# A change to a kernel

A Trainium2 kernel in raw Bass. Each change is traced through the code before it is run; then its result is given, and at the end why.

## The inputs

The reference program's inputs, by name, type and shape:

~~~text
x: float32 [10000, 1024]
src: int32 [5000]
dst: int32 [5000]
L0_gnn_rms_w: float32 [1024]
L0_gnn_W_down: float32 [1024, 256]
L0_gnn_Wl: float32 [256, 256]
L0_gnn_Wr: float32 [256, 256]
L0_gnn_att: float32 [4, 64]
L0_gnn_W_up: float32 [256, 1024]
L0_ffn_w1: float32 [64, 1024]
L0_ffn_b1: float32 [64]
L0_ffn_w2: float32 [1024, 64]
L0_ffn_b2: float32 [1024]
L1_gnn_W: float32 [1024, 1024]
L1_gnn_b: float32 [1024]
L1_ffn_w_gate: int32 [48, 1024]
L1_ffn_w_up: int32 [48, 1024]
L1_ffn_w_down: int32 [1024, 48]
~~~

## The kernel

This version passes the check below. Parts that the changes do not touch are left out, as marked.

~~~python
from contextlib import ExitStack
import concourse.bass as bass
# ... lines 3 to 8 stand in the diff
AX = mybir.AxisListType
RMAX = bass.bass_isa.ReduceOp.absmax
P = 128
N, D, E = 10000, 1024, 5000
HID, HEADS, FFN1, FFN2 = 256, 4, 64, 48
HD = HID // HEADS
KT = D // P
TPB = 4
BLK = TPB * P
NB = -(-N // BLK)
NP = NB * BLK
NT = NP // P
ET = -(-E // P)
EP = ET * P
UPROW = 64
LN_EPS, RMS_EPS, DEN_EPS = 1e-5, 1e-6, 1e-16
SLOPE, QP, MIN_RANGE = 0.2, 127.0, 1e-6
# ... lines 26 to 31 stand in the diff
        self.eng, self.sem, self.base, self.n = eng, sem, base, 0
    def link(self, ins):
        self.n += 1
        ins.then_inc(self.sem, 1)
        self.eng.wait_ge(self.sem, self.base + self.n)
def rsqrt_rest(nc, ch, var, sd, r, tmp):
    ch.link(nc.vector.reciprocal(r, sd))
    ch.link(nc.vector.tensor_tensor(tmp, r, r, ALU.mult))
    ch.link(nc.vector.tensor_tensor(tmp, tmp, var, ALU.mult))
    ch.link(nc.vector.tensor_scalar(tmp, tmp, -0.5, 1.5, ALU.mult, ALU.add))
    ch.link(nc.vector.tensor_tensor(r, r, tmp, ALU.mult))
def build(nc, x, xT, src_row, dst_row, src_col, dst_col, rms_w, W_down, Wl, Wr, att, W_up,
          w1T, b1, w2T, b2, gcnT, gcn_b, w_gateT, w_upT, w_downT, ident_in, out):
    T = nc.dram_tensor("node_rows", [NP, 2 * HID], FP32).ap()
    X1 = nc.dram_tensor("x1_rows", [NP, D], FP32).ap()
    X3 = nc.dram_tensor("x3_rows", [NP, D], FP32).ap()
    HP = nc.dram_tensor("h_rows", [NP, D], FP32).ap()
    DIS_D = nc.dram_tensor("dis_rows", [NP, 1], FP32).ap()
    by_src = [nc.dram_tensor(f"by_src_{n}", [EP, 1], FP32).ap() for n in ("src", "dst")]
    by_dst = [nc.dram_tensor(f"by_dst_{n}", [EP, 1], FP32).ap() for n in ("dst", "src")]
    T_half = T.rearrange("n (h c) -> (n h) c", h=2)
    keep = ExitStack()
    n_sem = [0]
    def maker(ctx):
        def sb(name, shape, dt=FP32):
            return ctx.enter_context(nc.sbuf_tensor(name, shape, dt))
        def ps(name, shape, dt=FP32):
            return ctx.enter_context(nc.psum_tensor(name, shape, dt))
        def sem(name):
            n_sem[0] += 1
            return ctx.enter_context(nc.semaphore(name))
        return sb, ps, sem
    def rows(ap, i, b, width):
        return ap[bass.ds(i * (2 * BLK) + b * BLK, BLK), 0:width].rearrange("(j p) d -> p j d", p=P)
    with keep:
        sbk, _, _ = maker(keep)
        ident = sbk("ident", [P, P])
        identb = sbk("identb", [P, P], BF16)
        dis = sbk("dis", [P, NT])
        e127 = sbk("e127", [P, 1])
        scal = sbk("scal", [P, 16])
        w1q = sbk("w1q", [P, KT, FFN1], BF16)
        w2q = sbk("w2q", [FFN1 + 3, D], BF16)
        b1c = sbk("b1c", [FFN1, 2])
        with ExitStack() as ctx:
            sb, ps, sem = maker(ctx)
# ... lines 78 to 105 left out
            s_w = sem("small_weights")
            s_const = sem("constants")
            s_chain = sem("sort_dve_chain")
# ... lines 109 to 116 left out
            s_sd = sem("degree_sqrt")
# ... lines 118 to 123 left out
            with nc.Block() as block:
                @block.sync
                def _(sp):
                    for s in (s_shift, s_hist):
                        sp.sem_inc(s, LEAD)
# ... lines 129 to 131 left out
                    for dst, s in ((ident[:, :], ident_in), (w2[:, :], w2T), (b2r[:, 0, :], b2), (b1c[:, 0:1], b1)):
                        sp.dma_start(dst, s).then_inc(s_w, 16)
                    sp.dma_start(w1[:, :, :], w1T.rearrange("(k p) h -> p k h", p=P)).then_inc(s_w, 16)
                    sp.wait_ge(s_b2, 1)
                    for k in range(3):
                        sp.dma_start(w2q[FFN1 + k:FFN1 + k + 1, :], b2p[:, k, :]).then_inc(s_b2in, 16)
                    sp.wait_ge(s_b2in, 48)
                    sp.wait_ge(s_dis, 1)
                    with nc.allow_non_contiguous_dma(reason="one value of every node"):
                        sp.dma_start(DIS_D.rearrange("(t p) o -> p (t o)", p=P), dis[:, :]).then_inc(s_end, 16)
                    sp.wait_ge(s_end, 16)
                @block.gpsimd
                def _(pool):
# ... lines 145 to 166 left out
                def _(act):
                    act.wait_ge(s_key, 1)
                    with act.Fori(0, ET) as t:
                        act.wait_ge(s_shift, LEAD + t)
                        nc.scalar.activation(junk_act[:, :], key[1][:, :], ACT.Sign, bias=col[1][:, bass.ds(t, 1)],
                                             scale=-1.0, accum_out=count[1][:, bass.ds(t, 1)]).then_inc(s_sign, 1)
                    act.wait_ge(s_deg, 1)
                    nc.scalar.activation(deg[:, 1, :], deg[:, 0, :], ACT.Sqrt).then_inc(s_sd, 1)
                @block.vector
                def _(dve):
# ... lines 177 to 189 left out
                    nc.vector.tensor_reduce(wmax[0:FFN1, 1:2], w2[:, :], AX.X, ALU.max,
                                            apply_absolute_value=True).then_inc(s_wmax, 1)
# ... lines 192 to 242 left out
                def _(pe):
                    pe.wait_ge(s_const, 7)
                    nc.tensor.matmul(hist[:, :], zero[:, :], zero[:, 0:NT], start=True, stop=False)
                    with pe.Fori(0, ET // 2) as i:
                        for u in range(2):
                            pe.wait_ge(s_hot, i * 2 + u + 1)
                            nc.tensor.matmul(hist[:, :], one_lo[:, u, :], one_hi[:, u, :], start=False,
                                             stop=False).then_inc(s_hist, 1)
                    nc.tensor.matmul(hist[:, :], zero[:, :], zero[:, 0:NT], start=False, stop=True).then_inc(s_hist, 1)
# ... lines 252 to 258 left out
            xb = sb("xb", [P, 2, TPB, D])
            xdT = sb("xdT", [P, 2, 2, BLK])
            lr = sb("lr", [P, 2, TPB, 2 * HID])
            st = sb("st", [P, 2, TPB, 2, 6])
            mv = sb("mv", [P, 2, TPB, 2])
            small = sb("small", [P, 2, 4, TPB])
# ... lines 265 to 389 left out
        with ExitStack() as ctx:
# ... lines 391 to 426 left out
            with nc.Block() as block:
                @block.sync
                def _(sp):
                    for s in (s_lgt, s_lge, s_oe, s_res, s_o):
                        sp.sem_inc(s, LEAD)
                    sp.dma_start(KB[:, :], by_dst[0][:, 0].partition_broadcast(P)).then_inc(s_in, 16)
                    with nc.allow_non_contiguous_dma(reason="one value of every edge"):
                        sp.dma_start(cols[:, 0, :], by_dst[0].rearrange("(t p) o -> p (t o)", p=P)).then_inc(s_in, 16)
                        sp.dma_start(cols[:, 1, :], by_dst[1].rearrange("(t p) o -> p (t o)", p=P)).then_inc(s_in, 16)
                        sp.dma_start(cols[:, 2, 0:ET - 1], by_dst[0][1:EP - P + 1].rearrange(
                            "(t p) o -> p (t o)", p=P)).then_inc(s_in, 16)
                        sp.dma_start(cols[0:P - 1, 2, ET - 1:ET], by_dst[0][EP - P + 1:EP]).then_inc(s_in, 16)
                        sp.dma_start(cols[P - 1:P, 2, ET - 1:ET], by_dst[0][0:1]).then_inc(s_in, 16)
                    sp.dma_start(a_row[:, :], att.partition_broadcast(P)).then_inc(s_in, 16)
# ... lines 441 to 460 left out
                def _(act):
                    for k in range(2):
                        act.wait_ge(s_dif, k + 1)
                        nc.scalar.activation(lg[k][:, :], lg[k][:, :], ACT.Exp).then_inc(s_exp, 1)
                    with act.Fori(0, NE) as i:
                        for s in range(2):
                            act.wait_ge(s_o, LEAD + i * 2 + s + 1)
                            act.wait_ge(s_res, LEAD + i * 2 + s)
                            nc.scalar.activation(OS[:, s, :], p_o[:, s, 0:HID], ACT.Copy).then_inc(s_oe, 1)
                @block.vector
                def _(dve):
# ... lines 472 to 488 left out
                    base = ch.n
                    STEPS = 4
                    with dve.Fori(0, NE) as i:
                        for s in range(2):
# ... lines 493 to 508 left out
                            nc.vector.tensor_reduce(lgc[:, s, :], msg[:, s, :].rearrange("p (a c) -> p a c", c=HD),
                                                    AX.X, ALU.add).then_inc(s_lgc, 1)
# ... lines 511 to 524 left out
                    for k in range(2):
                        nc.vector.tensor_tensor(lg[k][:, :], lg[k][:, :], lg[2][:, :],
                                                ALU.subtract).then_inc(s_dif, 1)
# ... lines 528 to 533 left out
                    dve.sem_inc(s_sc, 1)
# ... lines 535 to 559 left out
                def _(pe):
                    with pe.Fori(0, NE) as i:
                        for s in range(2):
                            pe.wait_ge(s_lgc, i * 2 + s + 1)
                            pe.wait_ge(s_lge, LEAD + i)
                            for k in range(2):
                                last = nc.tensor.transpose(p_lg[:, k, s, :], lgc[:, s, k * HEADS:(k + 1) * HEADS],
                                                           ident[:, :])
                            last.then_inc(s_lgt, 1)
                    pe.wait_ge(s_sc, 1)
                    for t in range(ET):
                        for j, k in enumerate((0, 1, 3)):
                            last = nc.tensor.transpose(p_w[:, j, t * HEADS:(t + 1) * HEADS],
                                                       lg[k][:, t * P:(t + 1) * P], ident[0:HEADS, 0:HEADS])
                    last.then_inc(s_pt, 1)
                    with pe.Fori(0, NE) as i:
                        for s in range(2):
                            t = i * 2 + s
                            pe.wait_ge(s_v, t + 1)
                            nc.tensor.matmul(p_o[:, s, 0:HID], SM[:, s, 0, :],
                                             XS[:, bass.ds(t, 1), :].rearrange("p o c -> p (o c)"),
                                             start=True, stop=False)
                            pe.wait_ge(s_oe, LEAD + t)
                            nc.tensor.matmul(p_o[:, s, 0:HID], SM[:, s, 1, :], OS[:, 1 - s, :],
                                             start=False, stop=True).then_inc(s_o, 1)
        with ExitStack() as node_ctx:
            sbn, _, _ = maker(node_ctx)
            mean1 = sbn("mean1", [P, NT])
            r1 = sbn("r1", [P, NT])
# ... lines 589 to 600 stand in the diff
            gated(nc, maker(ctx), rows, X3, w_gateT, w_upT, w_downT, ident, out)
    return n_sem
def block_stats(nc, ch, xs, st, mv, small, s_var, s_sd, want, dve, x_ready=None):
    for j in range(TPB):
        if x_ready is not None:
            dve.wait_ge(*x_ready(j))
        for h in range(2):
            last = nc.vector.bn_stats(st[:, j, h, :], xs[:, j, h * 512:(h + 1) * 512])
    ch.link(last)
    nc.vector.memset(small[:, 4, :], 0.0)
    for j in range(TPB):
        last = nc.vector.bn_aggr(mv[:, j, :], st[:, j])
    ch.link(last)
    ch.link(nc.vector.tensor_scalar(small[:, 0, :], mv[:, :, 1], LN_EPS, None, ALU.add))
    dve.sem_inc(s_var, 1)
    ch.link(nc.vector.tensor_scalar(small[:, 3, :], mv[:, :, 0], -1.0, None, ALU.mult))
# ... lines 617 to 625 stand in the diff
    x1 = sb("x1_mix", [P, 2, TPB, D])
    gap = sb("gap", [P, 2, D])
    st = sb("st_mix", [P, TPB, 2, 6])
    mv = sb("mv_mix", [P, TPB, 2])
    small = sb("small_mix", [P, 5, TPB])
# ... lines 631 to 636 stand in the diff
    s_g_free = sem("g_used")
    s_x_free = sem("mix_x_used")
    s_t = sem("g_turned")
    s_te = sem("g_copied")
    s_p = sem("update_in_psum")
    s_x1 = sem("x1_ready")
    s_var = sem("mix_var")
    s_sd = sem("mix_sd")
    s_mean = sem("mix_mean")
    s_gap = sem("gap_ready")
    s_far = sem("gap_used")
    s_out = [sem(f"x1_stored{s}") for s in range(2)]
    with nc.Block() as block:
        @block.sync
        def _(sp):
# ... lines 652 to 657 stand in the diff
                    sp.wait_ge(s_g_free, b + 1)
# ... lines 659 to 664 stand in the diff
            pe.sem_inc(s_g_free, 2)
            with pe.Fori(0, NB // 2) as i:
                for s in range(2):
                    b = i * 2 + s
                    pe.wait_ge(s_g[s], i * 16 + 16)
                    pe.wait_ge(s_te, LEAD + b * 2)
                    for m in range(2):
                        for j in range(TPB):
                            last = nc.tensor.transpose(p_t[:, m, j * P:(j + 1) * P], g[:, s, j, m * P:(m + 1) * P],
                                                       ident[:, :])
                        last.then_inc(s_t, 1)
                    pe.wait_ge(s_te, LEAD + b * 2 + 2)
# ... lines 677 to 686 left out
        def _(act):
            with act.Fori(0, NB // 2) as i:
                for s in range(2):
                    b = i * 2 + s
                    for m in range(2):
                        act.wait_ge(s_t, b * 2 + m + 1)
                        nc.scalar.activation(gT[:, s, m, :], p_t[:, m, :], ACT.Copy).then_inc(s_te, 1)
                    act.sem_inc(s_g_free, 1)
                    act.wait_ge(s_x1, LEAD + b * TPB + TPB)
                    act.dma_start(rows(X1, i, s, D), x1[:, s]).then_inc(s_out[s], 16)
                    act.wait_ge(s_var, b + 1)
                    nc.scalar.activation(small[:, 1, :], small[:, 0, :], ACT.Sqrt).then_inc(s_sd, 1)
                    act.wait_ge(s_mean, b + 1)
                    for j in range(TPB):
                        t = b * TPB + j
                        act.wait_ge(s_far, LEAD + t - 1) if j > 1 else (act.wait_ge(s_far, LEAD + b * TPB) if j == 0 else None)
                        nc.scalar.activation(gap[:, j % 2, :], x1[:, s, j, :], ACT.Abs,
                                             bias=small[:, 3, j:j + 1]).then_inc(s_gap, 1)
            for s in range(2):
                act.wait_ge(s_out[s], LEAD + NB // 2 * 16)
# ... lines 707 to 717 stand in the diff
                        dve.wait_ge(s_p, b * TPB + j + 1)
                        nc.vector.tensor_tensor(x1[:, s, j, :], p_x[:, j % 2, :], xb[:, s, j, :],
                                                ALU.add).then_inc(s_x1, 1)
                    dve.wait_ge(s_x1, LEAD + b * TPB + TPB)
                    dve.sem_inc(s_x_free, 1)
                    block_stats(nc, ch, x1[:, s], st, mv, small, s_var, s_sd, b + 1, dve)
                    ch.link(nc.vector.tensor_copy(r1[:, bass.ds(b * TPB, TPB)], small[:, 2, :]))
                    ch.link(nc.vector.tensor_copy(mean1[:, bass.ds(b * TPB, TPB)], small[:, 3, :]))
                    dve.sem_inc(s_mean, 1)
                    for j in range(TPB):
                        dve.wait_ge(s_gap, b * TPB + j + 1)
                        nc.vector.tensor_reduce(far1[:, bass.ds(b * TPB + j, 1)], gap[:, j % 2, :], AX.X,
                                                ALU.max).then_inc(s_far, 1)
                    assert ch.n == STEPS, ch.n
def quant1(nc, made, rows, X1, identb, w1q, b1c, scal, mean1, r1, far1, hT, hmax):
    sb, ps, sem = made
# ... lines 734 to 736 left out
    xb = sb("xb_q", [P, 2, TPB, D])
    y = sb("y_q", [P, 2, D])
    yq = sb("yq", [P, 2, D], BF16)
    yT = sb("yT_q", [P, 2, KT, BLK], BF16)
    p_t = ps("p_t_q", [P, 2, D], BF16)
    p_h = ps("p_h_q", [P, 2, BLK])
    s_chain = sem("quant_chain")
# ... lines 744 to 746 left out
    s_x = [sem(f"q_x1_loaded{s}") for s in range(2)]
    s_x_free = sem("q_x1_used")
    s_y = sem("scaled")
    s_yq = sem("rounded")
    s_t = sem("q_turned")
    s_te = sem("q_copied")
    s_h = sem("h_in_psum")
    s_hg = sem("h_gelu")
    s_hmax = sem("h_max")
    with nc.Block() as block:
        @block.sync
        def _(sp):
            for s in (s_yq, s_te, s_t, s_hg):
                sp.sem_inc(s, LEAD)
            with sp.Fori(0, NB // 2) as i:
                for s in range(2):
                    sp.wait_ge(s_x_free, (i * 2 + s) * TPB + TPB)
                    sp.dma_start(xb[:, s], rows(X1, i, s, D)).then_inc(s_x[s], 16)
        @block.gpsimd
        def _(pool):
            pool.wait_ge(s_top, 1)
            nc.gpsimd.partition_all_reduce(top[:, :], top[:, :], P, RMAX).then_inc(s_topall, 1)
        @block.scalar
        def _(act):
            act.sem_inc(s_x_free, 2 * TPB)
            act.wait_ge(s_sc, 1)
            with act.Fori(0, NB // 2) as i:
                for s in range(2):
                    b = i * 2 + s
                    act.wait_ge(s_x[s], i * 16 + 16)
                    for j in range(TPB):
                        t = b * TPB + j
                        act.wait_ge(s_yq, LEAD + t)
                        nc.scalar.activation(y[:, j % 2, :], xb[:, s, j, :], ACT.Identity,
                                             bias=c[:, bass.ds(t, 1)], scale=a[:, bass.ds(t, 1)]).then_inc(s_y, 1)
                        if j > 0:
                            act.wait_ge(s_t, LEAD + t)
                            nc.scalar.activation(yT[:, s, :, (j - 1) * P:j * P],
                                                 p_t[:, (j - 1) % 2, :].rearrange("p (k n) -> p k n", k=KT),
                                                 ACT.Copy).then_inc(s_te, 1)
                    act.wait_ge(s_t, LEAD + b * TPB + TPB)
                    nc.scalar.activation(yT[:, s, :, 3 * P:4 * P], p_t[:, 1, :].rearrange("p (k n) -> p k n", k=KT),
                                         ACT.Copy).then_inc(s_te, 1)
                    act.wait_ge(s_y, b * TPB + TPB)
                    act.sem_inc(s_x_free, TPB)
                    act.wait_ge(s_h, b + 1)
                    nc.scalar.activation(hT[:, bass.ds(b * BLK, BLK)], p_h[0:FFN1, s, :], ACT.Gelu,
                                         bias=b1c[:, 1:2], scale=scal[0:FFN1, 5:6]).then_inc(s_hg, 1)
        @block.vector
        def _(dve):
            ch = Chain(dve, s_chain)
            ch.link(nc.vector.tensor_tensor(a[:, :], far1[:, :], r1[:, :], ALU.mult))
            nc.vector.tensor_reduce(top[:, :], a[:, :], AX.X, ALU.max).then_inc(s_top, 1)
# ... lines 800 to 807 left out
            dve.sem_inc(s_sc, 1)
            base = ch.n
            with dve.Fori(0, NB // 2) as i:
                for s in range(2):
                    b = i * 2 + s
                    for j in range(TPB):
                        t = b * TPB + j
                        ch = Chain(dve, s_chain, t + base)
                        dve.wait_ge(s_y, t + 1)
                        dve.wait_ge(s_t, LEAD + t)
                        ch.link(nc.vector.tensor_scalar(yq[:, j % 2, :], y[:, j % 2, :], MAGIC, -MAGIC, ALU.add, ALU.add))
                        dve.sem_inc(s_yq, 1)
                    dve.wait_ge(s_hg, LEAD + b + 1)
                    nc.vector.tensor_reduce(hmax[0:FFN1, bass.ds(b, 1)], hT[:, bass.ds(b * BLK, BLK)], AX.X, ALU.max,
                                            apply_absolute_value=True).then_inc(s_hmax, 1)
            dve.wait_ge(s_hmax, NB)
            nc.vector.tensor_reduce(hmax[0:FFN1, NB - 1:NB], hT[:, (NB - 1) * BLK:N], AX.X, ALU.max,
                                    apply_absolute_value=True)
        @block.tensor
        def _(pe):
            with pe.Fori(0, NB // 2) as i:
                for s in range(2):
                    b = i * 2 + s
                    for j in range(TPB):
                        t = b * TPB + j
                        pe.wait_ge(s_yq, LEAD + t + 1)
                        pe.wait_ge(s_te, LEAD + t)
                        for k in range(KT):
                            last = nc.tensor.transpose(p_t[:, j % 2, k * P:(k + 1) * P],
                                                       yq[:, j % 2, k * P:(k + 1) * P], identb[:, :])
                        last.then_inc(s_t, 1)
                    pe.wait_ge(s_te, LEAD + b * TPB + TPB)
                    pe.wait_ge(s_hg, LEAD + b)
                    for k in range(KT):
# ... lines 842 to 867 stand in the diff
    s_top = sem("hmax_ready")
# ... lines 869 to 876 stand in the diff
    s_sd = sem("c_sd")
# ... lines 878 to 903 stand in the diff
            pool.wait_ge(s_top, 1)
# ... lines 905 to 968 stand in the diff
            ch = Chain(dve, s_chain)
            nc.vector.tensor_reduce(top[:, :], hmax[:, :], AX.X, ALU.max).then_inc(s_top, 1)
            dve.wait_ge(s_topall, 1)
# ... lines 972 to 1006 stand in the diff
    cols = sb("cols_e", [P, 4, ET])
    prev = sb("prev_e", [P, 1 + ET])
    idx = sb("idx_e", [P, 3, ET], I32)
    de = sb("dis_e", [P, ET])
# ... lines 1011 to 1016 left out
    s_chain = sem("e_chain")
# ... lines 1018 to 1025 left out
    with nc.Block() as block:
        @block.sync
        def _(sp):
            for s in (s_oe, s_res):
                sp.sem_inc(s, LEAD)
            sp.dma_start(KB[:, :], by_src[0][:, 0].partition_broadcast(P)).then_inc(s_in, 16)
            with nc.allow_non_contiguous_dma(reason="one value of every edge"):
                sp.dma_start(cols[:, 0, :], by_src[0].rearrange("(t p) o -> p (t o)", p=P)).then_inc(s_in, 16)
                sp.dma_start(cols[:, 1, :], by_src[1].rearrange("(t p) o -> p (t o)", p=P)).then_inc(s_in, 16)
                sp.dma_start(cols[:, 2, 0:ET - 1], by_src[0][1:EP - P + 1].rearrange(
                    "(t p) o -> p (t o)", p=P)).then_inc(s_in, 16)
                sp.dma_start(cols[0:P - 1, 2, ET - 1:ET], by_src[0][EP - P + 1:EP]).then_inc(s_in, 16)
                sp.dma_start(cols[P - 1:P, 2, ET - 1:ET], by_src[0][0:1]).then_inc(s_in, 16)
        @block.gpsimd
        def _(pool):
# ... lines 1041 to 1066 left out
        def _(dve):
# ... lines 1068 to 1078 left out
            dve.sem_inc(s_idx, 1)
# ... lines 1080 to 1085 left out
            with dve.Fori(0, ET // 4) as i:
                for s in range(4):
# ... lines 1088 to 1091 left out
                    nc.vector.scalar_tensor_tensor(X[:, s, :], OS[:, s % 2, :], de[:, bass.ds(t, 1)], X[:, s, :],
                                                   ALU.mult, ALU.add).then_inc(s_res, 1)
        @block.scalar
        def _(act):
            with act.Fori(0, ET // 4) as i:
                for s in range(4):
                    t = i * 4 + s
                    act.wait_ge(s_o, t + 1)
                    act.wait_ge(s_res, LEAD + t)
                    nc.scalar.activation(OS[:, s % 2, :], p_o[:, s % 2, :], ACT.Copy).then_inc(s_oe, 1)
        @block.tensor
        def _(pe):
            pe.wait_ge(s_idx, 1)
            with pe.Fori(0, ET // 4) as i:
                for s in range(4):
                    t = i * 4 + s
                    pe.wait_ge(s_sm, t + 1)
                    pe.wait_ge(s_g[s], i * 32 + 32)
                    pe.wait_ge(s_oe, LEAD + t)
                    for h in range(2):
                        c = slice(h * 512, (h + 1) * 512)
                        nc.tensor.matmul(p_o[:, s % 2, c], SM[:, s % 2, 0, :], H[:, s, c], start=True, stop=False)
                        last = nc.tensor.matmul(p_o[:, s % 2, c], SM[:, s % 2, 1, :], OS[:, 1 - s % 2, c],
                                                start=False, stop=True)
                    last.then_inc(s_o, 1)
def gated(nc, made, rows, X3, w_gateT, w_upT, w_downT, ident, out):
    sb, ps, sem = made
# ... lines 1119 to 1123 left out
    xb = sb("xb_g", [P, 3, TPB, D])
    y = sb("y_g", [P, 2, D])
    yT = sb("yT_g", [P, KT, BLK])
    hh = sb("hh_g", [FFN2, 2, BLK])
    st = sb("st_g", [P, TPB, 2, 6])
    mv = sb("mv_g", [P, TPB, 2])
    small = sb("small_g", [P, 5, TPB])
    p_t = ps("p_t_g", [P, D])
    p_g = ps("p_g", [P, 2, BLK])
    p_o = ps("p_o_g", [P, 2, D])
    s_w = sem("gated_weights")
    s_wz = sem("gated_zeros")
    s_wf = sem("gated_weights_ready")
    s_chain = sem("gated_chain")
    s_x = [sem(f"g_x3_loaded{s}") for s in range(2)]
    s_out = [sem(f"out_stored{s}") for s in range(2)]
    s_var = sem("g_var")
    s_sd = sem("g_sd")
    s_mean = sem("g_mean")
    s_y = sem("g_normed")
    s_t = sem("g_y_turned")
    s_te = sem("g_y_copied")
# ... lines 1146 to 1149 left out
    s_fin = sem("g_out_ready")
    with nc.Block() as block:
        @block.sync
        def _(sp):
            for s in (*s_out, s_te, s_hh, s_fin, s_t, s_gu):
                sp.sem_inc(s, LEAD)
            sp.wait_ge(s_wz, 1)
            sp.dma_start(wi[:, :, 0:FFN2], w_gateT.rearrange("(k p) h -> p k h", p=P)).then_inc(s_w, 16)
            sp.dma_start(wi[:, :, UPROW:M], w_upT.rearrange("(k p) h -> p k h", p=P)).then_inc(s_w, 16)
            sp.dma_start(di[:, :], w_downT).then_inc(s_w, 16)
            with sp.Fori(0, NB // 2) as i:
                for s in range(2):
                    sp.wait_ge(s_out[s], LEAD + i * 16)
                    sp.dma_start(xb[:, s], rows(X3, i, s, D)).then_inc(s_x[s], 16)
        @block.gpsimd
        def _(pool):
            nc.gpsimd.memset(wi[:, :, :], 0).then_inc(s_wz, 1)
# ... lines 1167 to 1285 left out
~~~

## The check

Each version is built for the chip and then run in the instruction-level simulator with its race detector on. The run must end, and the outputs must be finite and agree with the reference within bounds. A version can fail by a data race, a semaphore race, a deadlock, NaN or inf, wrong values, a read of memory that it has not written, or a refusal by the build. The simulator fills memory that was never written with NaN and refuses most reads of bytes that still belong to an earlier tile.

## Change 1, to the kernel above

~~~diff
--- before.py
+++ after.py
@@ -3,6 +3,7 @@
 from concourse import mybir
 FP32 = mybir.dt.float32
 BF16 = mybir.dt.bfloat16
+FP16 = mybir.dt.float16
 I32 = mybir.dt.int32
 ALU = mybir.AluOpType
 ACT = mybir.ActivationFunctionType
@@ -26,6 +27,7 @@
 MAGIC = 1.5 * 2.0 ** 23
 SKIP = float(2 ** 20)
 FAR = -1.0e30
+YSCALE, WMAX = 2.0 ** 10, 2.0 ** 12
 LEAD = 16
 class Chain:
     def __init__(self, eng, sem, base=0):
@@ -589,12 +591,15 @@
             far1 = sbn("far1", [P, NT])
             hT = sbn("hT", [FFN1, NP])
             hmax = sbn("hmax", [P, NB])
+            whi = sbn("whi", [P, KT, D], FP16)
+            wlo = sbn("wlo", [P, KT, D], FP16)
+            gscale = sbn("gscale", [P, 2])
             with ExitStack() as ctx:
-                mix(nc, maker(ctx), rows, T, x, X1, W_up, ident, mean1, r1, far1)
+                mix(nc, maker(ctx), rows, T, x, X1, W_up, gcnT, whi, wlo, gscale, ident, mean1, r1, far1)
             with ExitStack() as ctx:
                 quant1(nc, maker(ctx), rows, X1, identb, w1q, b1c, scal, mean1, r1, far1, hT, hmax)
             with ExitStack() as ctx:
-                conv(nc, maker(ctx), rows, X1, X3, HP, gcnT, gcn_b, w2q, ident, dis, scal, hT, hmax)
+                conv(nc, maker(ctx), rows, X1, X3, HP, gcn_b, whi, wlo, gscale, w2q, ident, dis, scal, hT, hmax)
         with ExitStack() as ctx:
             edges(nc, maker(ctx), X3, HP, DIS_D, by_src, e127)
         with ExitStack() as ctx:
@@ -617,9 +622,11 @@
     dve.wait_ge(s_sd, want)
     rsqrt_rest(nc, ch, small[:, 0, :], small[:, 1, :], small[:, 2, :], small[:, 4, :])
 STAT_STEPS = 9
-def mix(nc, made, rows, T, x, X1, W_up, ident, mean1, r1, far1):
+def mix(nc, made, rows, T, x, X1, W_up, gcnT, whi, wlo, gscale, ident, mean1, r1, far1):
     sb, ps, sem = made
     wu = sb("wu", [P, 2, D])
+    wst = sb("wst", [P, KT, D])
+    wtop = sb("wtop", [P, 1])
     g = sb("g", [P, 2, TPB, HID])
     gT = sb("gT", [P, 2, 2, BLK])
     xb = sb("xb_mix", [P, 2, TPB, D])
@@ -631,6 +638,11 @@
     p_t = ps("p_t_mix", [P, 2, BLK])
     p_x = ps("p_x_mix", [P, 2, D])
     s_w = sem("mix_weights")
+    s_gw = sem("gcn_weights")
+    s_gtop = sem("gcn_top")
+    s_gall = sem("gcn_top_all")
+    s_gsc = sem("gcn_scale")
+    s_pool = sem("gcn_split")
     s_chain = sem("mix_chain")
     s_g = [sem(f"g_loaded{s}") for s in range(2)]
     s_x = [sem(f"mix_x_loaded{s}") for s in range(2)]
@@ -652,6 +664,7 @@
             for s in (s_te, s_far, s_x1, *s_out):
                 sp.sem_inc(s, LEAD)
             sp.dma_start(wu[:, :, :], W_up.rearrange("(k p) n -> p k n", p=P)).then_inc(s_w, 16)
+            sp.dma_start(wst[:, :, :], gcnT.rearrange("(k p) n -> p k n", p=P)).then_inc(s_gw, 16)
             with sp.Fori(0, NB // 2) as i:
                 for s in range(2):
                     b = i * 2 + s
@@ -659,6 +672,19 @@
                     sp.dma_start(g[:, s], rows(T, i, s, HID)).then_inc(s_g[s], 16)
                     sp.wait_ge(s_x_free, b + 1)
                     sp.dma_start(xb[:, s], rows(x, i, s, D)).then_inc(s_x[s], 16)
+        @block.gpsimd
+        def _(pool):
+            pool.wait_ge(s_gtop, 1)
+            nc.gpsimd.partition_all_reduce(wtop[:, :], wtop[:, :], P, RMAX).then_inc(s_gall, 1)
+            pool.wait_ge(s_gsc, 1)
+            for k in range(KT):
+                nc.gpsimd.tensor_scalar(wst[:, k, :], wst[:, k, :], gscale[:, 0:1], 1.0, ALU.mult,
+                                        ALU.mult).then_inc(s_pool, 1)
+                pool.wait_ge(s_pool, 3 * k + 1)
+                nc.gpsimd.tensor_copy(whi[:, k, :], wst[:, k, :]).then_inc(s_pool, 1)
+                pool.wait_ge(s_pool, 3 * k + 2)
+                nc.gpsimd.tensor_tensor(wlo[:, k, :], wst[:, k, :], whi[:, k, :], ALU.subtract).then_inc(s_pool, 1)
+            pool.wait_ge(s_pool, 3 * KT)
         @block.tensor
         def _(pe):
             pe.wait_ge(s_w, 16)
@@ -707,11 +733,21 @@
         @block.vector
         def _(dve):
             dve.sem_inc(s_x_free, 2)
+            ch = Chain(dve, s_chain)
+            dve.wait_ge(s_gw, 16)
+            nc.vector.tensor_reduce(wtop[:, :], wst[:, :, :], AX.XY, ALU.max,
+                                    apply_absolute_value=True).then_inc(s_gtop, 1)
+            dve.wait_ge(s_gall, 1)
+            ch.link(nc.vector.tensor_scalar(wtop[:, :], wtop[:, :], 1e-30, 1.0 / WMAX, ALU.max, ALU.mult))
+            ch.link(nc.vector.reciprocal(gscale[:, 0:1], wtop[:, :]))
+            ch.link(nc.vector.tensor_scalar(gscale[:, 1:2], wtop[:, :], 1.0 / YSCALE, None, ALU.mult))
+            dve.sem_inc(s_gsc, 1)
+            base = ch.n
             STEPS = STAT_STEPS + 2
             with dve.Fori(0, NB // 2) as i:
                 for s in range(2):
                     b = i * 2 + s
-                    ch = Chain(dve, s_chain, b * STEPS)
+                    ch = Chain(dve, s_chain, b * STEPS + base)
                     dve.wait_ge(s_x[s], i * 16 + 16)
                     dve.wait_ge(s_out[s], LEAD + i * 16)
                     for j in range(TPB):
@@ -842,26 +878,25 @@
                         last = nc.tensor.matmul(p_h[0:FFN1, s, :], w1q[:, k, :], yT[:, s, k, :], start=(k == 0),
                                                 stop=(k == KT - 1))
                     last.then_inc(s_h, 1)
-def conv(nc, made, rows, X1, X3, HP, gcnT, gcn_b, w2q, ident, dis, scal, hT, hmax):
+def conv(nc, made, rows, X1, X3, HP, gcn_b, whi, wlo, gscale, w2q, ident, dis, scal, hT, hmax):
     sb, ps, sem = made
-    w = sb("w_gcn", [P, KT, D])
     brow = sb("b_gcn", [P, D])
     top = sb("top_c", [P, 1])
     hs = sb("hs", [FFN1, BLK])
     hq = sb("hq", [FFN1 + 3, 2, BLK], BF16)
     ones = sb("ones3", [3, BLK], BF16)
     xb = sb("xb_c", [P, 2, TPB, D])
-    ub = sb("ub_c", [P, 2, D])
     y = sb("y_c", [P, 2, D])
-    yT = sb("yT_c", [P, 2, D])
-    hb = sb("hb_c", [P, 4, D])
+    yhi = sb("yhi", [P, 2, D], FP16)
+    ylo = sb("ylo", [P, 2, D], FP16)
+    hb = sb("hb_c", [P, TPB, D])
     st = sb("st_c", [P, TPB, 2, 6])
     mv = sb("mv_c", [P, TPB, 2])
-    small = sb("small_c", [P, 5, TPB])
+    small = sb("small_c", [P, 2, 5, TPB])
     p_u = ps("p_u", [P, D])
     p_t = ps("p_t_c", [P, D])
     p_h = ps("p_h_c", [P, 2, D])
-    s_w = sem("conv_weights")
+    s_w = sem("conv_bias")
     s_ones = sem("conv_ones")
     s_onesin = sem("conv_ones_in")
     s_chain = sem("conv_chain")
@@ -869,8 +904,9 @@
     s_topall = sem("hmax_all")
     s_x = [sem(f"c_x1_loaded{s}") for s in range(2)]
     s_x3 = [sem(f"x3_stored{s}") for s in range(2)]
-    s_hp = [sem(f"h_stored{s}") for s in range(4)]
+    s_hp = [sem(f"h_stored{s}") for s in range(TPB)]
     s_hq = sem("hq_ready")
+    s_hqc = sem("hq_scaled")
     s_u = sem("ffn_in_psum")
     s_x2 = sem("x2_ready")
     s_var = sem("c_var")
@@ -878,26 +914,43 @@
     s_mean = sem("c_mean")
     s_y = sem("c_normed")
     s_t = sem("c_turned")
-    s_te = sem("c_copied")
+    s_hi = sem("c_high_ready")
+    s_lo = sem("c_low_ready")
     s_h = sem("c_h_in_psum")
     s_hb = sem("c_bias_added")
     s_hd = sem("c_h_scaled")
     s_fin = sem("x3_ready")
+    leads = (s_x2, s_hqc, s_hi, s_lo, s_hb, s_h, s_t, *s_x3, *s_hp)
+    PAIRS = NB // 2
+    CHAIN = STAT_STEPS + 1
+    def run(eng, part):
+        with eng.Fori(0, PAIRS - 1) as i:
+            part(i, 0, True, True)
+            part(i, 1, True, True)
+        part(PAIRS - 1, 0, True, False)
+        part(PAIRS - 1, 1, False, False)
     with nc.Block() as block:
         @block.sync
         def _(sp):
-            for s in (*s_x3, s_x2, s_te, s_hb, s_t, s_h, *s_hp):
+            for s in leads:
                 sp.sem_inc(s, LEAD)
-            sp.dma_start(w[:, :, :], gcnT.rearrange("(k p) n -> p k n", p=P)).then_inc(s_w, 16)
             sp.dma_start(brow[:, :], gcn_b.partition_broadcast(P)).then_inc(s_w, 16)
+            sp.dma_start(xb[:, 0], rows(X1, 0, 0, D)).then_inc(s_x[0], 16)
             sp.wait_ge(s_ones, 1)
             for s in range(2):
                 sp.dma_start(hq[FFN1:FFN1 + 3, s, :], ones[:, :]).then_inc(s_onesin, 16)
-            with sp.Fori(0, NB // 2) as i:
-                for s in range(2):
-                    b = i * 2 + s
-                    sp.wait_ge(s_x3[s], LEAD + i * 16)
-                    sp.dma_start(xb[:, s], rows(X1, i, s, D)).then_inc(s_x[s], 16)
+            def part(i, s, front, _):
+                b = i * 2 + s
+                if front:
+                    sp.wait_ge(s_x3[1 - s], LEAD + (i + s) * 16 * TPB)
+                    sp.dma_start(xb[:, 1 - s], rows(X1, i + s, 1 - s, D)).then_inc(s_x[1 - s], 16)
+                for j in range(TPB):
+                    t = b * TPB + j
+                    sp.wait_ge(s_fin, t + 1)
+                    sp.dma_start(X3[bass.ds(t * P, P), :], xb[:, s, j, :]).then_inc(s_x3[s], 16)
+            run(sp, part)
+            for s in range(2):
+                sp.wait_ge(s_x3[s], LEAD + PAIRS * 16 * TPB)
         @block.gpsimd
         def _(pool):
             nc.gpsimd.memset(ones[:, :], 1.0).then_inc(s_ones, 1)
@@ -905,64 +958,82 @@
             nc.gpsimd.partition_all_reduce(top[:, :], top[:, :], P, RMAX).then_inc(s_topall, 1)
         @block.tensor
         def _(pe):
-            pe.wait_ge(s_w, 32)
+            def ffn(bb, slot, j):
+                pe.wait_ge(s_hq, bb + 1)
+                pe.wait_ge(s_x2, LEAD + bb * TPB + j)
+                for h in range(2):
+                    last = nc.tensor.matmul(p_u[:, h * 512:(h + 1) * 512], hq[:, slot, j * P:(j + 1) * P],
+                                            w2q[:, h * 512:(h + 1) * 512], start=True, stop=True)
+                last.then_inc(s_u, 1)
+            def turn(t, u):
+                pe.wait_ge(s_y, t + 1)
+                pe.wait_ge(s_lo, LEAD + t)
+                for k in range(KT):
+                    last = nc.tensor.transpose(p_t[:, k * P:(k + 1) * P], y[:, u, k * P:(k + 1) * P], ident[:, :])
+                last.then_inc(s_t, 1)
+            def product(u, h):
+                c = slice(h * 512, (h + 1) * 512)
+                for n, (yy, ww) in enumerate(((yhi, whi), (yhi, wlo), (ylo, whi))):
+                    for k in range(KT):
+                        last = nc.tensor.matmul(p_h[:, u, c], yy[:, u, k * P:(k + 1) * P], ww[:, k, c],
+                                                start=(n == 0 and k == 0), stop=(n == 2 and k == KT - 1))
+                return last
             pe.wait_ge(s_onesin, 32)
-            with pe.Fori(0, NB // 2) as i:
-                for s in range(2):
-                    b = i * 2 + s
-                    pe.wait_ge(s_hq, b + 1)
-                    for j in range(TPB):
-                        pe.wait_ge(s_x2, LEAD + b * TPB + j)
-                        for h in range(2):
-                            last = nc.tensor.matmul(p_u[:, h * 512:(h + 1) * 512], hq[:, s, j * P:(j + 1) * P],
-                                                    w2q[:, h * 512:(h + 1) * 512], start=True, stop=True)
-                        last.then_inc(s_u, 1)
-                    for j in range(TPB):
-                        t = b * TPB + j
-                        pe.wait_ge(s_y, t + 1)
-                        pe.wait_ge(s_te, LEAD + t)
-                        for k in range(KT):
-                            last = nc.tensor.transpose(p_t[:, k * P:(k + 1) * P], y[:, j % 2, k * P:(k + 1) * P],
-                                                       ident[:, :])
-                        last.then_inc(s_t, 1)
-                        pe.wait_ge(s_te, LEAD + t + 1)
-                        if j == 0:
-                            pe.wait_ge(s_hb, LEAD + b * TPB)
-                        elif j > 1:
-                            pe.wait_ge(s_hb, LEAD + t - 1)
-                        for h in range(2):
-                            for k in range(KT):
-                                last = nc.tensor.matmul(p_h[:, j % 2, h * 512:(h + 1) * 512],
-                                                        yT[:, j % 2, k * P:(k + 1) * P],
-                                                        w[:, k, h * 512:(h + 1) * 512], start=(k == 0),
-                                                        stop=(k == KT - 1))
-                        last.then_inc(s_h, 1)
+            for j in range(TPB):
+                ffn(0, 0, j)
+            turn(0, 0)
+            def part(i, s, front, _):
+                b = i * 2 + s
+                for j in range(TPB):
+                    t = b * TPB + j
+                    if front and j in (1, 2):
+                        ffn(b + 1, 1 - s, 2 * j - 1)
+                    if j < TPB - 1 or front:
+                        turn(t + 1, (j + 1) % 2)
+                    pe.wait_ge(s_lo, LEAD + t + 1)
+                    pe.wait_ge(s_hb, LEAD + t - 1)
+                    product(j % 2, 0)
+                    if front and j in (0, 1):
+                        ffn(b + 1, 1 - s, 2 * j)
+                    product(j % 2, 1).then_inc(s_h, 1)
+            run(pe, part)
         @block.scalar
         def _(act):
-            with act.Fori(0, NB // 2) as i:
-                for s in range(2):
-                    b = i * 2 + s
-                    act.wait_ge(s_var, b + 1)
-                    nc.scalar.activation(small[:, 1, :], small[:, 0, :], ACT.Sqrt).then_inc(s_sd, 1)
-                    act.wait_ge(s_mean, b + 1)
-                    for j in range(TPB):
-                        t = b * TPB + j
-                        act.wait_ge(s_t, LEAD + t)
-                        nc.scalar.activation(y[:, j % 2, :], xb[:, s, j, :], ACT.Identity, bias=small[:, 3, j:j + 1],
-                                             scale=small[:, 2, j:j + 1]).then_inc(s_y, 1)
-                        act.wait_ge(s_t, LEAD + t + 1)
-                        act.wait_ge(s_h, LEAD + t)
-                        nc.scalar.activation(yT[:, j % 2, :], p_t[:, :], ACT.Copy).then_inc(s_te, 1)
-                        act.wait_ge(s_hb, LEAD + t + 1)
-                        nc.scalar.activation(hb[:, j, :], hb[:, j, :], ACT.Copy,
-                                             scale=dis[:, bass.ds(t, 1)]).then_inc(s_hd, 1)
-                        act.wait_ge(s_hd, t + 1)
-                        act.dma_start(HP[bass.ds(t * P, P), :], hb[:, j, :]).then_inc(s_hp[j], 16)
-                    act.wait_ge(s_fin, b * TPB + TPB)
-                    act.dma_start(rows(X3, i, s, D), xb[:, s]).then_inc(s_x3[s], 16)
-            for s in range(2):
-                act.wait_ge(s_x3[s], LEAD + NB // 2 * 16)
-            for j in range(4):
+            def deviation(bb, slot):
+                act.wait_ge(s_var, bb + 1)
+                nc.scalar.activation(small[:, slot, 1, :], small[:, slot, 0, :], ACT.Sqrt).then_inc(s_sd, 1)
+            def norm(bb, slot, j):
+                act.wait_ge(s_mean, bb + 1)
+                act.wait_ge(s_t, LEAD + bb * TPB + j - 1)
+                nc.scalar.activation(y[:, j % 2, :], xb[:, slot, j, :], ACT.Identity, bias=small[:, slot, 3, j:j + 1],
+                                     scale=small[:, slot, 2, j:j + 1]).then_inc(s_y, 1)
+            def high(t, u):
+                act.wait_ge(s_t, LEAD + t + 1)
+                act.wait_ge(s_h, LEAD + t - 1)
+                nc.scalar.activation(yhi[:, u, :], p_t[:, :], ACT.Copy).then_inc(s_hi, 1)
+            deviation(0, 0)
+            norm(0, 0, 0)
+            norm(0, 0, 1)
+            high(0, 0)
+            def part(i, s, front, _):
+                b = i * 2 + s
+                for j in range(TPB):
+                    t = b * TPB + j
+                    if j < TPB - 1 or front:
+                        high(t + 1, (j + 1) % 2)
+                    if j < 2:
+                        norm(b, s, j + 2)
+                    elif front:
+                        if j == 2:
+                            deviation(b + 1, 1 - s)
+                        norm(b + 1, 1 - s, j - 2)
+                    act.wait_ge(s_hb, LEAD + t + 1)
+                    nc.scalar.activation(hb[:, j, :], hb[:, j, :], ACT.Copy,
+                                         scale=dis[:, bass.ds(t, 1)]).then_inc(s_hd, 1)
+                    act.wait_ge(s_hd, t + 1)
+                    act.dma_start(HP[bass.ds(t * P, P), :], hb[:, j, :]).then_inc(s_hp[j], 16)
+            run(act, part)
+            for j in range(TPB):
                 act.wait_ge(s_hp[j], LEAD + NB * 16)
         @block.vector
         def _(dve):
@@ -972,35 +1043,70 @@
             ch.link(nc.vector.tensor_scalar(scal[:, 7:8], top[:, :], MIN_RANGE, 1.0 / QP, ALU.max, ALU.mult))
             ch.link(nc.vector.tensor_tensor(scal[:, 8:9], scal[:, 7:8], scal[:, 1:2], ALU.mult))
             ch.link(nc.vector.reciprocal(scal[:, 9:10], scal[:, 7:8]))
-            dve.wait_ge(s_w, 32)
             base = ch.n
-            STEPS = STAT_STEPS + 3
-            with dve.Fori(0, NB // 2) as i:
-                for s in range(2):
-                    b = i * 2 + s
-                    ch = Chain(dve, s_chain, b * STEPS + base)
-                    ch.link(nc.vector.tensor_scalar(hs[:, :], hT[:, bass.ds(b * BLK, BLK)], scal[0:FFN1, 9:10], MAGIC,
-                                                    ALU.mult, ALU.add))
-                    ch.link(nc.vector.tensor_scalar(hq[0:FFN1, s, :], hs[:, :], -MAGIC, None, ALU.add))
-                    dve.sem_inc(s_hq, 1)
-                    dve.wait_ge(s_x[s], i * 16 + 16)
-                    for j in range(TPB):
-                        dve.wait_ge(s_u, b * TPB + j + 1)
-                        nc.vector.scalar_tensor_tensor(xb[:, s, j, :], p_u[:, :], scal[:, 8:9], xb[:, s, j, :],
-                                                       ALU.mult, ALU.add).then_inc(s_x2, 1)
-                    dve.wait_ge(s_x2, LEAD + b * TPB + TPB)
-                    block_stats(nc, ch, xb[:, s], st, mv, small, s_var, s_sd, b + 1, dve)
-                    ch.link(nc.vector.tensor_tensor(small[:, 3, :], small[:, 3, :], small[:, 2, :], ALU.mult))
-                    dve.sem_inc(s_mean, 1)
-                    for j in range(TPB):
-                        t = b * TPB + j
-                        dve.wait_ge(s_h, LEAD + t + 1)
-                        dve.wait_ge(s_hp[j], LEAD + b * 16)
-                        nc.vector.tensor_tensor(hb[:, j, :], p_h[:, j % 2, :], brow[:, :], ALU.add).then_inc(s_hb, 1)
-                        dve.wait_ge(s_hd, t + 1)
-                        nc.vector.scalar_tensor_tensor(xb[:, s, j, :], hb[:, j, :], dis[:, bass.ds(t, 1)],
-                                                       xb[:, s, j, :], ALU.mult, ALU.add).then_inc(s_fin, 1)
-                    assert ch.n == STEPS, ch.n
+            def quantise(bb, slot):
+                dve.wait_ge(s_hqc, LEAD + bb)
+                nc.vector.tensor_scalar(hs[:, :], hT[:, bass.ds(bb * BLK, BLK)], scal[0:FFN1, 9:10], MAGIC,
+                                        ALU.mult, ALU.add).then_inc(s_hqc, 1)
+                dve.wait_ge(s_hqc, LEAD + bb + 1)
+                nc.vector.tensor_scalar(hq[0:FFN1, slot, :], hs[:, :], -MAGIC, None, ALU.add).then_inc(s_hq, 1)
+            def second(bb, slot, js, n):
+                if n == 0:
+                    dve.wait_ge(s_x[slot], s_x_count(bb, slot))
+                for j in js:
+                    dve.wait_ge(s_u, bb * TPB + j + 1)
+                    nc.vector.scalar_tensor_tensor(xb[:, slot, j, :], p_u[:, :], scal[:, 8:9], xb[:, slot, j, :],
+                                                   ALU.mult, ALU.add).then_inc(s_x2, 1)
+                    dve.wait_ge(s_x2, LEAD + bb * TPB + j + 1)
+                    for h in range(2):
+                        last = nc.vector.bn_stats(st[:, j, h, :], xb[:, slot, j, h * 512:(h + 1) * 512])
+                return last
+            def s_x_count(bb, slot):
+                return (bb - slot) * 8 + 16
+            def moments(bb, slot, last):
+                ch = Chain(dve, s_chain, bb * CHAIN + base)
+                sm = small[:, slot]
+                ch.link(last)
+                nc.vector.memset(sm[:, 4, :], 0.0)
+                for j in range(TPB):
+                    last = nc.vector.bn_aggr(mv[:, j, :], st[:, j])
+                ch.link(last)
+                ch.link(nc.vector.tensor_scalar(sm[:, 0, :], mv[:, :, 1], LN_EPS, None, ALU.add))
+                dve.sem_inc(s_var, 1)
+                ch.link(nc.vector.tensor_scalar(sm[:, 3, :], mv[:, :, 0], -YSCALE, None, ALU.mult))
+                dve.wait_ge(s_sd, bb + 1)
+                rsqrt_rest(nc, ch, sm[:, 0, :], sm[:, 1, :], sm[:, 2, :], sm[:, 4, :])
+                ch.link(nc.vector.tensor_tensor(sm[:, 3, :], sm[:, 3, :], sm[:, 2, :], ALU.mult))
+                nc.vector.tensor_scalar(sm[:, 2, :], sm[:, 2, :], YSCALE, None, ALU.mult).then_inc(s_mean, 1)
+                assert ch.n == CHAIN, ch.n
+            def low(t, u):
+                dve.wait_ge(s_hi, LEAD + t + 1)
+                nc.vector.tensor_tensor(ylo[:, u, :], p_t[:, :], yhi[:, u, :], ALU.subtract).then_inc(s_lo, 1)
+            quantise(0, 0)
+            quantise(1, 1)
+            moments(0, 0, second(0, 0, range(TPB), 0))
+            low(0, 0)
+            dve.wait_ge(s_w, 16)
+            def part(i, s, front, more):
+                b = i * 2 + s
+                for j in range(TPB):
+                    t = b * TPB + j
+                    if j < TPB - 1 or front:
+                        low(t + 1, (j + 1) % 2)
+                    if front and j < TPB - 1:
+                        last = second(b + 1, 1 - s, ((0,), (1, 2), (3,))[j], j)
+                        if j == 2:
+                            moments(b + 1, 1 - s, last)
+                    if more and j == TPB - 1:
+                        quantise(b + 2, s)
+                    dve.wait_ge(s_h, LEAD + t + 1)
+                    dve.wait_ge(s_hp[j], LEAD + b * 16)
+                    nc.vector.scalar_tensor_tensor(hb[:, j, :], p_h[:, j % 2, :], gscale[:, 1:2], brow[:, :],
+                                                   ALU.mult, ALU.add).then_inc(s_hb, 1)
+                    dve.wait_ge(s_hd, t + 1)
+                    nc.vector.scalar_tensor_tensor(xb[:, s, j, :], hb[:, j, :], dis[:, bass.ds(t, 1)],
+                                                   xb[:, s, j, :], ALU.mult, ALU.add).then_inc(s_fin, 1)
+            run(dve, part)
 def edges(nc, made, X3, HP, DIS_D, by_src, e127):
     sb, ps, sem = made
     KB = sb("KB_e", [P, EP])
~~~

### Trace

1. Hunks in order.
 - Constants: FP16, YSCALE = 1024, WMAX = 4096.
 - Node scope: `whi`, `wlo`, `gscale`; new arguments for `mix` and `conv`.
 - `mix`: `wst`, `wtop`, five semaphores, a load of `gcnT`, a Pool block, a DVE prologue, chain base moved.
 - `conv` allocations: `w`, `ub`, `yT` go; `yhi`, `ylo` come; `small` gets a slot axis. Semaphores `s_hqc`, `s_hi`, `s_lo` come, `s_te` goes; `leads` and `run` added.
 - `conv` engines: SP prefetches and stores X3; PE, ACT and DVE are software-pipelined one tile and one block ahead.

2. Space at `mix`, where the new tensors meet. NB = 20, NP = 10240, NT = 80.
 - Kept: 512+256+320+4+64+1024+2048+8 = 4236.
 - Node: 960+40960+80+16384+16384+8 = 74776.
 - `mix`: `wu`, `g`, `gT`, `gap` at 8192 each; `wst`, `xb`, `x1` at 32768 each; 4+192+32+80 more: 131380.
 - Total 210392 bytes. The Trainium skill (SBUF) leaves about 208 KiB after the descriptor scratch, so about 2,400 bytes remain; rounding the small tensors to 32 bytes costs 136. It fits, narrowly. `conv` needs about 75 KB on top of 79 KB. PSUM in `conv` is 2+2+4 = 8 banks, unchanged.

3. Is `gscale` or `whi` read before it is written? DVE waits `s_gw` 16 and reduces `wst` into `wtop`; Pool waits `s_gtop`, reduces across partitions, increments `s_gall`. DVE then makes max/4096, its reciprocal and max/4096/1024, each linked, before `sem_inc(s_gsc, 1)`. Pool scales `wst` only after `s_gsc`. For k=0 the waits are 1 and 2; for k=1, 4 and 5; at the end 24 = 3*KT. Each value needs every earlier Pool increment, so the cross-core hazard of consecutive Pool instructions is covered. `conv` reads all three in a later Block, with Pool's last wait before the end of this one.

4. `mix` chain count: three links give base = 3, and the loop uses `b * STEPS + base`; `assert ch.n == STEPS` still sees 9+2 = 11. The count holds. SP issues `wst` before any loop wait, so DVE's prologue cannot stall it.

5. Do the scales overflow FP16? A normalised row of 1024 values stays below 32 in magnitude, so y is under 32768. Scaled weights stay at or below 4096. `sm[3]` = -1024·mean·r is formed before `sm[2]` is multiplied by 1024. `gscale[:,1]` undoes both scales. The three products drop only low·low. Values agree to near fp32.

6. X1 loads. SP loads block 0 up front. At part(0,0) it waits `s_x3[1]` ≥ 16 and loads block 1; at part(0,1) it waits `s_x3[0]` ≥ 16+64, all four stores of block 0, and loads block 2. DVE wants (bb-slot)*8+16: block 1 slot 1 gives 16, block 2 slot 0 gives 32, block 19 slot 1 gives 160. These match ten loads per slot. Four stores share one semaphore, but only their full sum is awaited. ACT's reads of the overwritten slot precede `s_fin` through y, turn, product and bias.

7. Is `p_t`, a single buffer, overwritten early? turn(t) waits `s_lo` ≥ 16+t, so low(t-1) is done, and low follows `s_hi`, so high(t-1) is done too. ACT and DVE reads of these banks are thereby ordered: low waits `s_hi` 16+t+1. No bank meeting is left.

8. Double buffers. norm(t) waits `s_t` 16+t-1, turn(t-2) done, before writing `y[t%2]`. high(t) waits `s_h` 16+t-1, product(t-2) done, before `yhi`; low follows high, so `ylo` inherits it. product(t) waits `s_hb` 16+t-1, so bias(t-2) has read `p_h[t%2]`. At t=0 those waits are 15, below the 16 that SP adds in one step; PE's and DVE's own increments cannot come first, since each comes only behind the wait for 15 on its own semaphore. `p_u`: ffn j waits `s_x2` 16+4bb+j, the previous `second`.

9. Is there a wait cycle? Part 0 by hand.
 - PE at j=0: turn(1), product(0,h0), ffn(1,0), product h1. DVE: low(1), second of block 1 tile 0, then `s_h` 17. ACT: high(1), norm(2), `s_hb` 17.
 - j=1: PE ffn(1) needs second(0), done; turn(2) needs norm(2), done; ffn(2) after h0 needs second(1), which DVE does without waiting on that product.
 - j=2: PE ffn(3), turn(3). DVE: low(3), second(3), `moments(1)`, which waits `s_sd` 2. ACT: high(3), then `deviation`, then norm(1,0) on `s_mean` 2. ACT reached j=2 from `s_hb` of tile 1, already given. No cycle.
 - j=3: PE turn(4) needs norm of block 1 tile 0, done at ACT j=2; then product(3).

10. Trips at the end. `run` loops i = 0..8, then calls part(9,0,True,False), part(9,1,False,False). Quantise is called for 0, 1 and 2..19: twenty. In part(9,1) turn, high and low run for j<3, norm for j<2, so 80 tiles each. `s_hp[j]` ends at 16+320, `s_x3` at 16+640; both are awaited.

11. `moments`: links are one bn_stats, one bn_aggr, two scalars, five in `rsqrt_rest`, one product: 10 = STAT_STEPS+1. The last `sm[2]` scaling carries `s_mean`, which ACT awaits. The slot axis keeps block b's norm reads apart from block b+1's statistics; reuse two blocks later follows every `s_h` of the old block.

12. Can `hs` be overwritten while the previous quantise still reads it? In the prologue quantise(1) writes `hs` right behind the second instruction of quantise(0); `s_hqc` counts only first instructions. This is a write after a read on VectorE. The Trainium skill (VectorE) says the next op does not start until the pipe empties, and its stale-data warning concerns reads after writes; `s_hqc` covers the read after write. `hb` in part(9,1) against the final add of part(9,0) is the same kind, with waits between. `hq[slot]` was read by ffn(bb-2), awaited through `s_u`.

13. Operands. low takes one PSUM input and one SBUF input; the bias instruction likewise. Matmul operands are both FP16; transposes stay fp32 to fp32 PSUM. Pool touches SBUF only. `start` clears one bank, since each half of `p_h[:, u]` is its own 2 KiB, so the ffn between halves disturbs nothing.

14. No fault was found. The riskiest new access is the reuse of `p_t` by the early turn(t+1), closed by `pe.wait_ge(s_lo, LEAD + t)`. Remaining doubts are the roughly 2,400 bytes of room in `mix` and the same-engine reuse of `hs`. The forecast is that it passes.

Verdict before the run: it passes the check (chance of passing: 82 in 100).

### Result

The version failed with a data race.

~~~text
RaceCondition: Single-core race (core 0)
WRITE(hs) without proper synchronization with prior op READ(hs) which is DVE instruction #1937, but this WRITE is only synchronized with DVE instructions through #1936.
Prior Instruction I-5047 : DVE TensorScalarPtr wait:S[hq_scaled]>=17 out=[dt.bfloat16@hq_set:[[1024, 64], [1, 512]]] in=[dt.float32@hs_set:[[512, 64], [1, 512]], -12582912] op0=AluOpType.add reverse0=False op1=AluOpType.bypass reverse1=False apply_transpose=False is_tensor_scalar_addr=False is_scalar_tensor_tensor=False is_tensor_tensor_scan=False negate_second_output=False  update:S[hq_ready]++1
Current Instruction I-5049 : DVE TensorScalarPtr wait:S[hq_scaled]>=17 out=[dt.float32@hs_set:[[512, 64], [1, 512]]] in=[dt.float32@hT_set+512:[[10240, 64], [1, 512]], dt.float32@scal_set+9:[[16, 64], [1, 1]], 12582912] op0=AluOpType.mult reverse0=False op1=AluOpType.add reverse1=False apply_transpose=False is_tensor_scalar_addr=False is_scalar_tensor_tensor=False is_tensor_tensor_scan=False negate_second_output=False  update:S[hq_scaled]++1
~~~

## Trying a fix

The message names I-5047, the second instruction of `quantise(0, 0)`, as reading `hs`, and I-5049, the first of `quantise(1, 1)`, as overwriting it. I-5047 is DVE instruction #1937; the write is synchronized only through #1936. Both wait for `hq_scaled` at 17, which counts only the first instruction of `quantise(0, 0)`. Step 12 saw this pair and accepted it on engine order. The read increments `s_hq`, but DVE never waits on that count. The back-to-back prologue calls set the race off. A repair must make DVE await the read before `hs` is written again; a wait at the end of `quantise` covers every call and needs no lead. The printed in-loop reuses already have later waits between.

~~~diff
--- before.py
+++ after.py
@@ -1051,4 +1051,5 @@
                 dve.wait_ge(s_hqc, LEAD + bb + 1)
                 nc.vector.tensor_scalar(hq[0:FFN1, slot, :], hs[:, :], -MAGIC, None, ALU.add).then_inc(s_hq, 1)
+                dve.wait_ge(s_hq, bb + 1)
             def second(bb, slot, js, n):
                 if n == 0:
~~~

After call `bb`, `s_hq` has had exactly `bb + 1` increments, all from DVE, so the new wait ends when the read of `hs` completes and depends on no other engine. It can close no cycle, and no space or chain count changes. The remaining risk is a second fault behind this early one, in the pipelined order of `conv` or in its numerical bounds; the printed buffer waits appear complete. Chance of passing: 83 in 100.

The patched version stopped with an error in the simulator.

~~~text
RuntimeError: Attempt to update semaphore #118 hidden_ready but uncleared and last updated by dis_ready
~~~

### A second try, on top of the first

The run shows the `hs` race no longer reported; another fault that it hid now shows. `hidden_ready`, likely `s_hh` of `gated`, got semaphore #118, last updated and never cleared under `dis_ready`, likely `s_dis` of the first phase. Change 1 adds five semaphores in `mix`, and in `conv` `s_hi`, `s_lo` and `s_hqc` for `s_te`: seven more. The kernel before the change passes, so the longer sequence of requests likely wraps onto used numbers. SP leads `s_out` and `s_te` of `gated` first without complaint, which puts the overrun likely near the end. A repair must take seven back: share `s_w` for loads in `mix` and `conv`, one handshake semaphore in `mix` and one for `top`, and `s_hq` for both quantise steps. Dropping whole additions would undo the change.

~~~diff
--- before.py
+++ after.py
@@ -639,8 +639,4 @@
     p_x = ps("p_x_mix", [P, 2, D])
     s_w = sem("mix_weights")
-    s_gw = sem("gcn_weights")
-    s_gtop = sem("gcn_top")
-    s_gall = sem("gcn_top_all")
-    s_gsc = sem("gcn_scale")
     s_pool = sem("gcn_split")
     s_chain = sem("mix_chain")
@@ -665,5 +661,5 @@
                 sp.sem_inc(s, LEAD)
             sp.dma_start(wu[:, :, :], W_up.rearrange("(k p) n -> p k n", p=P)).then_inc(s_w, 16)
-            sp.dma_start(wst[:, :, :], gcnT.rearrange("(k p) n -> p k n", p=P)).then_inc(s_gw, 16)
+            sp.dma_start(wst[:, :, :], gcnT.rearrange("(k p) n -> p k n", p=P)).then_inc(s_w, 16)
             with sp.Fori(0, NB // 2) as i:
                 for s in range(2):
@@ -675,18 +671,18 @@
         @block.gpsimd
         def _(pool):
-            pool.wait_ge(s_gtop, 1)
-            nc.gpsimd.partition_all_reduce(wtop[:, :], wtop[:, :], P, RMAX).then_inc(s_gall, 1)
-            pool.wait_ge(s_gsc, 1)
+            pool.wait_ge(s_pool, 1)
+            nc.gpsimd.partition_all_reduce(wtop[:, :], wtop[:, :], P, RMAX).then_inc(s_pool, 1)
+            pool.wait_ge(s_pool, 3)
             for k in range(KT):
                 nc.gpsimd.tensor_scalar(wst[:, k, :], wst[:, k, :], gscale[:, 0:1], 1.0, ALU.mult,
                                         ALU.mult).then_inc(s_pool, 1)
-                pool.wait_ge(s_pool, 3 * k + 1)
+                pool.wait_ge(s_pool, 3 * k + 4)
                 nc.gpsimd.tensor_copy(whi[:, k, :], wst[:, k, :]).then_inc(s_pool, 1)
-                pool.wait_ge(s_pool, 3 * k + 2)
+                pool.wait_ge(s_pool, 3 * k + 5)
                 nc.gpsimd.tensor_tensor(wlo[:, k, :], wst[:, k, :], whi[:, k, :], ALU.subtract).then_inc(s_pool, 1)
-            pool.wait_ge(s_pool, 3 * KT)
+            pool.wait_ge(s_pool, 3 * KT + 3)
         @block.tensor
         def _(pe):
-            pe.wait_ge(s_w, 16)
+            pe.wait_ge(s_w, 32)
             pe.sem_inc(s_g_free, 2)
             with pe.Fori(0, NB // 2) as i:
@@ -735,12 +731,12 @@
             dve.sem_inc(s_x_free, 2)
             ch = Chain(dve, s_chain)
-            dve.wait_ge(s_gw, 16)
+            dve.wait_ge(s_w, 32)
             nc.vector.tensor_reduce(wtop[:, :], wst[:, :, :], AX.XY, ALU.max,
-                                    apply_absolute_value=True).then_inc(s_gtop, 1)
-            dve.wait_ge(s_gall, 1)
+                                    apply_absolute_value=True).then_inc(s_pool, 1)
+            dve.wait_ge(s_pool, 2)
             ch.link(nc.vector.tensor_scalar(wtop[:, :], wtop[:, :], 1e-30, 1.0 / WMAX, ALU.max, ALU.mult))
             ch.link(nc.vector.reciprocal(gscale[:, 0:1], wtop[:, :]))
             ch.link(nc.vector.tensor_scalar(gscale[:, 1:2], wtop[:, :], 1.0 / YSCALE, None, ALU.mult))
-            dve.sem_inc(s_gsc, 1)
+            dve.sem_inc(s_pool, 1)
             base = ch.n
             STEPS = STAT_STEPS + 2
@@ -899,13 +895,10 @@
     s_w = sem("conv_bias")
     s_ones = sem("conv_ones")
-    s_onesin = sem("conv_ones_in")
     s_chain = sem("conv_chain")
     s_top = sem("hmax_ready")
-    s_topall = sem("hmax_all")
     s_x = [sem(f"c_x1_loaded{s}") for s in range(2)]
     s_x3 = [sem(f"x3_stored{s}") for s in range(2)]
     s_hp = [sem(f"h_stored{s}") for s in range(TPB)]
     s_hq = sem("hq_ready")
-    s_hqc = sem("hq_scaled")
     s_u = sem("ffn_in_psum")
     s_x2 = sem("x2_ready")
@@ -921,5 +914,5 @@
     s_hd = sem("c_h_scaled")
     s_fin = sem("x3_ready")
-    leads = (s_x2, s_hqc, s_hi, s_lo, s_hb, s_h, s_t, *s_x3, *s_hp)
+    leads = (s_x2, s_hi, s_lo, s_hb, s_h, s_t, *s_x3, *s_hp)
     PAIRS = NB // 2
     CHAIN = STAT_STEPS + 1
@@ -939,5 +932,5 @@
             sp.wait_ge(s_ones, 1)
             for s in range(2):
-                sp.dma_start(hq[FFN1:FFN1 + 3, s, :], ones[:, :]).then_inc(s_onesin, 16)
+                sp.dma_start(hq[FFN1:FFN1 + 3, s, :], ones[:, :]).then_inc(s_w, 16)
             def part(i, s, front, _):
                 b = i * 2 + s
@@ -956,9 +949,9 @@
             nc.gpsimd.memset(ones[:, :], 1.0).then_inc(s_ones, 1)
             pool.wait_ge(s_top, 1)
-            nc.gpsimd.partition_all_reduce(top[:, :], top[:, :], P, RMAX).then_inc(s_topall, 1)
+            nc.gpsimd.partition_all_reduce(top[:, :], top[:, :], P, RMAX).then_inc(s_top, 1)
         @block.tensor
         def _(pe):
             def ffn(bb, slot, j):
-                pe.wait_ge(s_hq, bb + 1)
+                pe.wait_ge(s_hq, bb * 2 + 2)
                 pe.wait_ge(s_x2, LEAD + bb * TPB + j)
                 for h in range(2):
@@ -979,5 +972,5 @@
                                                 start=(n == 0 and k == 0), stop=(n == 2 and k == KT - 1))
                 return last
-            pe.wait_ge(s_onesin, 32)
+            pe.wait_ge(s_w, 48)
             for j in range(TPB):
                 ffn(0, 0, j)
@@ -1040,5 +1033,5 @@
             ch = Chain(dve, s_chain)
             nc.vector.tensor_reduce(top[:, :], hmax[:, :], AX.X, ALU.max).then_inc(s_top, 1)
-            dve.wait_ge(s_topall, 1)
+            dve.wait_ge(s_top, 2)
             ch.link(nc.vector.tensor_scalar(scal[:, 7:8], top[:, :], MIN_RANGE, 1.0 / QP, ALU.max, ALU.mult))
             ch.link(nc.vector.tensor_tensor(scal[:, 8:9], scal[:, 7:8], scal[:, 1:2], ALU.mult))
@@ -1046,10 +1039,9 @@
             base = ch.n
             def quantise(bb, slot):
-                dve.wait_ge(s_hqc, LEAD + bb)
                 nc.vector.tensor_scalar(hs[:, :], hT[:, bass.ds(bb * BLK, BLK)], scal[0:FFN1, 9:10], MAGIC,
-                                        ALU.mult, ALU.add).then_inc(s_hqc, 1)
-                dve.wait_ge(s_hqc, LEAD + bb + 1)
+                                        ALU.mult, ALU.add).then_inc(s_hq, 1)
+                dve.wait_ge(s_hq, bb * 2 + 1)
                 nc.vector.tensor_scalar(hq[0:FFN1, slot, :], hs[:, :], -MAGIC, None, ALU.add).then_inc(s_hq, 1)
-                dve.wait_ge(s_hq, bb + 1)
+                dve.wait_ge(s_hq, bb * 2 + 2)
             def second(bb, slot, js, n):
                 if n == 0:
@@ -1088,5 +1080,5 @@
             moments(0, 0, second(0, 0, range(TPB), 0))
             low(0, 0)
-            dve.wait_ge(s_w, 16)
+            dve.wait_ge(s_w, 48)
             def part(i, s, front, more):
                 b = i * 2 + s
~~~

Four semaphores go in `mix` and three in `conv`, so the total equals the passing kernel's. In `mix` the shared count runs 1, 2, 3, then 24 Pool increments to 27; each increment follows the wait on the previous one. `s_hq` rises by two per block, with a wait after each. Shared loads are awaited only at their full 32 and 48. The risk is a miscounted wait, a different reuse rule, or a later fault in values. Chance of passing: 77 in 100.

The patched version passed the check.

The last run confirms both cures together, though not on a chip; the first patch had run alone, where the race on `hs` was no longer reported, but the second was not run without the wait of the first, and the reuse order was a guess at left-out lines. PE in `mix` now waits for `gcnT` too. "A repair must take seven back" is unproven: seven restores the old total, and fewer may do. "Each increment follows the wait on the previous one" is false between `wlo` k and the next `tensor_scalar`.

## Why change 1 failed

The deciding rule fits the message: when a buffer's last reader and its next writer are both VectorE instructions, the writer needs a wait that covers the reader, or an explicit drain between the two. Before the change, each link in the code that `quantise` replaced waited for its own instruction, the read of `hs` included.

On a chip the harm is unclear, as none was run. The Trainium skill on VectorE says an instruction that is not held may start early, and it measures stale reads after writes.

The second fault has its own rule, from the simulator's error: a semaphore number that one name has left above 0 may not be updated under another before it is cleared. The Trainium skill's overview gives 256 semaphores per NeuronCore, so names requested phase after phase draw on a limited set. The kernel before the change stayed clear of the error with its smaller total; the patched version returns to that total and passes. That the numbers are handed out in turn remains an inference from these runs.

The trace in hindsight. Step 12 reached the exact pair and closed it wrongly. It quoted that "the next op does not start until the pipe empties", but the same section of the Trainium skill adds that an op which is not held starts earlier, and calls the drain no data-visibility fence. Step 12 had itself recorded that `s_hqc` counts only first instructions.

The removed code showed the need: `ch.link(nc.vector.tensor_scalar(hq[0:FFN1, s, :], hs[:, :], -MAGIC, None, ALU.add))` waited for the read of `hs` before anything followed.

Later calls were safe for a reason the step did not give for `hs`: `second` waits on `s_u`, whose `ffn` waits on `s_hq`. Only the two prologue calls have no wait between them that counts the read.

Step 1 listed the semaphores that come and go, but no step added them up. Step 2 did so for bytes alone. The net seven was there to count, though the printed lines do not show the limit.

To carry over. When a chained scratch buffer is moved to its own semaphore, check that the wait before its next write counts the instruction that last reads it, and do so for back-to-back prologue calls, even on one engine. Count the semaphores that a change adds across all phases as well as its bytes.
